# A change to a kernel

A Trainium2 kernel in raw Bass. Each change is traced through the code before it is run; then its result is given, and at the end why.

## The inputs

The reference program's inputs, by name, type and shape:

~~~text
x: float32 [4096, 128]
adj: float32 [4096, 4096]
L0_gnn_d_list: float32 [3, 4096]
L0_gnn_weight: float32 [128, 128]
L0_gnn_filt: float32 [3, 4096]
L0_gnn_bias: float32 [128]
L1_gnn_t: float32 [1]
L1_gnn_alpha: float32 [1]
L1_gnn_W: float32 [128, 128]
L1_gnn_b: float32 [128]
L2_gnn_W1: float32 [128, 128]
L2_gnn_b1: float32 [128]
L2_gnn_W2: float32 [128, 128]
L2_gnn_b2: float32 [128]
L3_gnn_W: float32 [128, 256]
L3_gnn_b: float32 [128]
~~~

## The kernel

This version passes the check below. Parts that the changes do not touch are left out, as marked.

~~~python
from contextlib import ExitStack
import concourse.bass as bass
from concourse import mybir
F32 = mybir.dt.float32
F16 = mybir.dt.float16
BF16 = mybir.dt.bfloat16
U32 = mybir.dt.uint32
ALU = mybir.AluOpType
ACT = mybir.ActivationFunctionType
AXX = mybir.AxisListType.X
P = 128
CHUNK = 512
# ... lines 13 to 42 left out
def gnn_kernel(nc, x, adj, d_list, w0, filt, bias0, alpha, w1, b1, wz, bz, w2, b2, w3, b3, out):
    N, D = x.shape
    JD = d_list.shape[0]
    KT = N // P
    NCH = N // CHUNK
    NAT_UNITS = KT // TPC
# ... lines 49 to 52 left out
    x_dram = [None, nc.dram_tensor("x1_scratch", [N, D], F32).ap(), nc.dram_tensor("x2_scratch", [N, D], F32).ap(),
              nc.dram_tensor("x3_scratch", [N, D], F32).ap()]
    x_dram[0] = x
    y_dram = nc.dram_tensor("y_scratch", [N, D], F32).ap()
    part_dram = nc.dram_tensor("part_scratch", [NCH, P, CHUNK], F32).ap()
    with ExitStack() as ctx:
# ... lines 59 to 62 left out
        def sem(name):
            return ctx.enter_context(nc.semaphore(name))
# ... lines 65 to 88 left out
        zT = yop[0][:, :, :, :].rearrange("p h t f -> p h (t f)")
        def res_rows(half, c0, chunks):
            held = yop[0][:, half, c0 * TPC:(c0 + chunks) * TPC, :].rearrange("p t f -> p (t f)")
            return held.bitcast(F32).rearrange("p (c t f) -> p c t f", c=chunks, t=TPC // 2)
        hT = sb("hT", [P, CHUNK], F32)
        xT = sb("xT", [P, CHUNK], F32)
        t_nat = sb("t_nat", [P, TPC, D], F32)
        xin = sb("xin", [P, TPC, D], F32)
        assert near_end + tile_elems <= region_elems
# ... lines 98 to 103 stand in the diff
        tiles = tiles + [region[:, near_end:near_end + tile_elems].rearrange("p (h n) -> p h n", h=2)]
        assert len(tiles) == TILE_SLOTS
        ident = sb("ident", [P, P], F32)
        w0_sb, wz_sb = (sb(n, [D, D], F32) for n in ("w0_sb", "wz_sb"))
        w2_sb = w0_sb
        wT = sb("wT", [D, 3, D], F32)
        ident16 = wT[:, 0, 0:D // 2].bitcast(BF16)
        bias = {k: sb(f"bias{k}", [P, D], F32) for k in (1, 2, 3)}
        bias[4], bias[5] = bias[2], bias[1]
# ... lines 113 to 122 left out
        dinv = sb("dinv", [P, KT], F32)
        dinv2 = inv_deg
        droot = dinv
        stats = sb("stats", [P, TPC, 6], F32)
        mv = sb("mv", [P, TPC, 2], F32)
        std = sb("std", [P, TPC], F32)
        rstd = sb("rstd", [P, TPC], F32)
# ... lines 130 to 137 left out
        S = bias[3][:, :].rearrange("p (t r) -> p t r", r=TOP)
# ... lines 139 to 143 left out
        pnat = ps("pnat", [P, TPC, D])
        pxT = ps("pxT", [P, CHUNK])
        setup_rows = pnat[:, 0, 0:JD * KT]
        def sq_bank(par):
            return pt[3][:, :].bitcast(BF16)[0:3, par * CHUNK:(par + 1) * CHUNK]
        wide = [acc[0][:, :], acc[1][:, :], pnat[:, :, :].rearrange("p t f -> p (t f)"), pxT[:, :]]
# ... lines 150 to 157 left out
        par_loaded, late_loaded, consts, ident_made = [sem(f"par_loaded{q}") for q in range(2)], sem("late_loaded"), sem("consts"), sem("ident_made")
        x0_loaded = [sem(f"x0_loaded{q}") for q in range(X_PARTS)]
        y0_ready = sem("y0_ready")
        setup_pe, setup_dve = sem("setup_pe"), sem("setup_dve")
        nat_loaded = [sem(f"nat_loaded{s}") for s in range(4)]
        rows_summed_act, rows_summed_dve = sem("rows_summed_act"), sem("rows_summed_dve")
        tr_done, high_done, low_done = sem("tr_done"), sem("high_done"), sem("low_done")
        stage_used = sem("stage_used")
        stage_stored = [[sem(f"stage_stored{s}_{part}") for part in range(len(STORES))] for s in range(2)]
        unit_loaded = [sem(f"unit_loaded{s}") for s in range(UPC)]
# ... lines 168 to 176 stand in the diff
        chain_dve, rows_closed = sem("chain_dve"), sem("rows_closed")
        chain_pool, S_scaled = sem("chain_pool"), sem("S_scaled")
        sq_ready, sqT_full, sqT_ready = sem("sq_ready"), sem("sqT_full"), sem("sqT_ready")
        near_full, near_copied, near_used = sem("near_full"), sem("near_copied"), sem("near_used")
        d2_ready, S_ready, deg_ready, root_ready = sem("d2_ready"), sem("S_ready"), sem("deg_ready"), sem("root_ready")
        dinv_ready, yhi_ready, yw_full, yw_ready = sem("dinv_ready"), sem("yhi_ready"), sem("yw_full"), sem("yw_ready")
        x2_loaded = [sem(f"x2_loaded{b}") for b in range(2)]
        y_stored = [sem(f"y_stored{b}") for b in range(2)]
        tile_loaded = [sem(f"tile_loaded{s}") for s in range(TILE_SLOTS)]
        tile_used = sem("tile_used")
        late_loaded_unit = [sem(f"late_loaded_unit{s}") for s in range(UPC)]
        late_used = sem("late_used")
        res_loaded = sem("res_loaded")
        gath_used, x3_used = sem("gath_used"), sem("x3_used")
        x3_loaded = [sem(f"x3_loaded{t}") for t in range(X3_BUFFERS)]
        gath_loaded = [sem(f"gath_loaded{t}") for t in range(TPC)]
        def nth(passes, p, c):
            return passes.index(p) * NCH + c + 1
        ALL = [0, 1, 2, 3, 4, 5]
# ... lines 196 to 203 stand in the diff
                  if KEPT + (u + 1) * UNIT > early_tiles(c)]
        def slot1(c, u):
            return LAST_SLOT1 if (c, u) == (NCH - 1, UPC - 1) else u
        def units1(slot):
            return [unit for unit in UNITS1 if slot1(*unit[:2]) == slot]
        def released1(k):
            c, u = UNITS1[k][:2]
            return (acc_full, nth(ALL, 1, c)) if u == UPC - 1 else (unit_used, used1(k))
        def used1(k):
# ... lines 213 to 220 left out
        def late_released(k):
            if ends_chunk(k):
                return acc_full, nth(ALL, *LATE[k][:2])
            return late_used, sum(1 for before in range(k + 1) if not ends_chunk(before))
        def late_loads(k):
            return LATE_SLOTS[:k + 1].count(LATE_SLOTS[k])
        def each_chunk(eng, body, unrolled=2):
            for c in range(unrolled):
                body(c, c % 2, c // 2)
            with eng.Fori(unrolled // 2, NCH // 2) as pair:
                body(pair * 2, 0, pair)
                body(pair * 2 + 1, 1, pair)
        def first(c):
            return isinstance(c, int) and c == 0
        def rows(t, c):
            return t[bass.ds(c * CHUNK, CHUNK), :].rearrange("(t p) f -> p t f", p=P)
        def per_row(v, c):
            return v[:, bass.ds(c * TPC, TPC)].unsqueeze(2).to_broadcast([P, TPC, D])
        def over_tiles(v):
            return v[:, :].unsqueeze(1).to_broadcast([P, TPC, D])
        PARAM_LOADS = [(t_nat[:, 0, :], w1), (t_nat[:, 1:3, :], w3.rearrange("o (h f) -> o h f", h=2)),
# ... lines 242 to 249 left out
        def _(sp):
            def load_natural(c, par, m):
                for u in range(NAT_UNITS):
                    s = u % 4
                    if not (isinstance(c, int) and c == 0 and u < 4):
                        before = c * NAT_UNITS + (u - 4) + 1
                        sp.wait_ge(tr_done, before * TPC)
                        sp.nop(nofuse=True)
                        sp.wait_ge(rows_summed_dve, before * ROW_PIECES)
                        sp.nop(nofuse=True)
                        sp.wait_ge(rows_summed_act, before * ROW_PIECES)
                    sp.dma_start(nat[s], adj[bass.ds(c * CHUNK, CHUNK), u * CHUNK:(u + 1) * CHUNK]
                                 .rearrange("(t p) k -> p t k", p=P)).then_inc(nat_loaded[s], 16)
                    if first(c) and u < X_PARTS:
# ... lines 264 to 266 left out
            each_chunk(sp, load_natural)
# ... lines 268 to 288 left out
            def stream(p):
                def units(c, par, m):
                    order = range(UPC)
                    if p == 2 and first(c):
                        order = sorted(order, key=lambda u: (UNITS1.index(units1(u)[-1]), u))
                    for u in order:
                        if p == 2 and first(c):
# ... lines 296 to 303 left out
                each_chunk(sp, units)
# ... lines 305 to 329 left out
            sp.wait_ge(yop_ready, nth(YOP, "y", NCH - 1))
# ... lines 331 to 336 left out
        def _(pool):
            pool.memset(ident[:, :], 0.0).then_inc(ident_made, 1)
            pool.memset(ones3[:, :], 0.0).then_inc(ident_made, 1)
            pool.memset(eps_ln[:, :], 1e-5).then_inc(consts, 1)
            pool.memset(eps_d2[:, :], 1e-10).then_inc(consts, 1)
            pool.memset(gath_all[:, :, :, :], 0.0).then_inc(consts, 1)
            pool.wait_ge(ident_made, 2)
            pool.memset(ones3[0:3, :], 1.0).then_inc(consts, 1)
            pool.affine_select(out=ident[:, :], in_=ident[:, :], compare_op=ALU.not_equal, fill=1.0, base=0,
                               pattern=[[-1, P]], channel_multiplier=1).then_inc(ident_made, 1)
            for dst, src in PARAM_LOADS[1::2]:
                pool.dma_start(dst, src).then_inc(par_loaded[1], 16)
            def store_units(c, par, m):
                for u in range(UPC):
                    s = (par * UPC + u) % 2
                    for part, (k0, k1) in enumerate(STORES):
                        pool.wait_ge(low_done, c * KT + KEPT + u * UNIT + k1)
                        pool.nop(nofuse=True)
                        cols = slice(k0 * 2 * CHUNK, k1 * 2 * CHUNK)
# ... lines 356 to 370 stand in the diff
                if c > 2:
# ... lines 372 to 380 stand in the diff
            def load_x2(g):
                pool.dma_start(x2_in[g % 2], rows(x_dram[2], g)).then_inc(x2_loaded[g % 2], 16)
            pool.wait_ge(acc_full, 4 * NCH)
            load_x2(0)
            load_x2(1)
            steps = [0]
            def step(ins):
                steps[0] = steps[0] + 1
                ins.then_inc(chain_pool, 1)
                pool.wait_ge(chain_pool, steps[0])
            def distances(g_tiles, g):
                pool.wait_ge(near_used, (g + 1) * TPC)
                step(nc.gpsimd.tensor_scalar(S[:, g_tiles, :], top8[:, g_tiles, 0:TOP], -2.0 / (Z_SCALE * Z_SCALE), None,
                                             ALU.mult))
                step(nc.gpsimd.tensor_tensor(S[:, g_tiles, :], S[:, g_tiles, :],
                                             sq[:, g_tiles].unsqueeze(2).to_broadcast([P, TPC, TOP]), ALU.add))
                nc.gpsimd.tensor_scalar(S[:, g_tiles, :], S[:, g_tiles, :], 0.0, None, ALU.max).then_inc(d2_ready, 1)
            def degree_sums(g_tiles, g):
                pool.wait_ge(S_ready, 2 * g + 2)
                step(nc.gpsimd.tensor_tensor(droot[:, g_tiles], rs[:, g_tiles], S[:, g_tiles, 0], ALU.add))
                for r in range(1, TOP):
                    last = nc.gpsimd.tensor_tensor(droot[:, g_tiles], droot[:, g_tiles], S[:, g_tiles, r], ALU.add)
                    if r < TOP - 1:
                        step(last)
                last.then_inc(deg_ready, 1)
            def scales(g_tiles, g):
                pool.wait_ge(dinv_ready, g + 1)
                nc.gpsimd.tensor_tensor(S[:, g_tiles, :], S[:, g_tiles, :], dinv2[:, g_tiles].unsqueeze(2)
                                        .to_broadcast([P, TPC, TOP]), ALU.mult).then_inc(S_scaled, 1)
            def low_y(g_tiles, g):
# ... lines 411 to 413 left out
                for t in range(TPC):
                    kt = g * TPC + t
                    last = nc.gpsimd.tensor_scalar(x2[:, t, :], x2[:, t, :], dinv2y[:, kt:kt + 1], None, ALU.mult)
                step(last)
                nc.gpsimd.tensor_tensor(yop[1][:, 1, g_tiles, :], x2, yop[1][:, 0, g_tiles, :], ALU.subtract
                                        ).then_inc(yop_ready, 1)
            for g in range(NCH):
# ... lines 421 to 423 left out
                pool.dma_start(rows(y_dram, g), yw[g % 2]).then_inc(y_stored[g % 2], 16)
                if g + 2 < NCH:
                    pool.wait_ge(yop_ready, nth(YOP, "y", g))
# ... lines 427 to 429 left out
            x2_rows = x_dram[2].rearrange("(c t p) f -> p t c f", p=P, t=TPC)
            for t in range(TPC):
                pool.dma_start(res_rows(t // 2, 0, NCH)[:, :, t % 2, :], x2_rows[:, t, :, :]).then_inc(res_loaded, 16)
            pool.wait_ge(near_used, KT)
            for b in range(2):
                pool.wait_ge(y_stored[b], 16 * NCH // 2)
            for c in range(NCH):
                for t in range(TPC):
                    if c > 0:
                        pool.wait_ge(gath_used, (c - 1) * TPC + t + 1)
                    for r in range(TOP):
                        pool.indirect_dma_start(gath[t][:, r, :], None, y_dram,
# ... lines 442 to 448 stand in the diff
                pool.dma_start(gath[c % X3_BUFFERS], rows(x_dram[3], c)).then_inc(x3_loaded[c % X3_BUFFERS], 16)
        def act_epilogue(act, p, c, par):
            n = nth(ALL, p, c)
            if p in (2, 5):
                act.wait_ge(xT_full, nth(XT, p, c))
                if not (p == 2 and isinstance(c, int) and c == 0):
                    act.wait_ge(nat_full, n - 1)
                act.wait_ge(hT_ready, n - 1)
                turned = late_turn if p == 5 else pxT
                nc.scalar.activation(xT[:, :], turned[:, :], ACT.Copy,
                                     scale=one_alpha[:, 0:1] if p == 2 else 1.0).then_inc(xT_ready, 1)
            if p in (0, 3, 4, 5) or (p == 1 and isinstance(c, int) and c < 2):
                act.wait_ge(acc_full, n)
                if not (p == 0 and isinstance(c, int) and c == 0):
                    act.wait_ge(nat_full, n - 1)
# ... lines 464 to 477 stand in the diff
                act.dma_start(dst, src).then_inc(par_loaded[0], 16)
            act.wait_ge(consts, 3)
            def split_high(c, par, m):
                for kt in range(KT):
                    g = c * KT + kt
                    act.wait_ge(tr_done, g + 1)
                    if kt < KEPT:
                        dst = kept[:, bass.ds(c, 1), kt, 0, :].rearrange("p c n -> p (c n)")
                    else:
                        u = (kt - KEPT) // UNIT
                        s = (par * UPC + u) % 2
                        if (kt - KEPT) % UNIT == 0 and not (isinstance(c, int) and c * UPC + u < 2):
# ... lines 490 to 493 left out
                        for part, (k0, k1) in enumerate(STORES):
                            if (kt - KEPT) % UNIT == k0 and not (isinstance(c, int) and c * UPC + u < 2):
# ... lines 496 to 498 left out
                    if kt % 2 == 1:
# ... lines 500 to 503 left out
                        if kt == 1 and not (isinstance(c, int) and c < 2):
                            act.wait_ge(rows_closed, c - 1)
                        if not (first(c) and u == 0):
                            act.wait_ge(rows_summed_act, n - 1)
                        discard = (xin, xout)[t // 2][:, :, :].rearrange("p t f -> p (t f)").bitcast(BF16)
                        nc.scalar.activation(discard[:, 0:CHUNK], nat[u % 4][:, t, :], ACT.Copy,
                                             accum_out=rs_part[par][:, u, t:t + 1]).then_inc(rows_summed_act, 1)
                    if kt == 7 and not first(c):
                        act_epilogue(act, 0, c - 1, 1 - par)
                    if kt == KT - 1 and not (isinstance(c, int) and c < 2):
                        act.wait_ge(part_full, c - 1)
                        if not isinstance(c, int) or c > 2:
# ... lines 516 to 519 left out
                        act.dma_start(part_dram[bass.ds(c, 1), :, :].rearrange("c p n -> (c p) n"), xT[:, :]
                                      ).then_inc(part_stored, 16)
            each_chunk(act, split_high, 4)
            act_epilogue(act, 0, NCH - 1, 1)
            act.wait_ge(deg_ready, 1)
            nc.scalar.activation(droot[:, :], rs[:, :], ACT.Sqrt).then_inc(root_ready, 1)
            for p in (1, 2):
                each_chunk(act, lambda c, par, m, p=p: act_epilogue(act, p, c, par))
            def copy_squares(c, par):
                act.wait_ge(sqT_full, c + 1)
# ... lines 530 to 535 stand in the diff
                    n = i * NCH + j
                    act.wait_ge(near_full, n + 1)
                    nc.scalar.activation(near[i % 2][:, j * CHUNK:(j + 1) * CHUNK], pt[n % NEAR_BANKS][:, :],
                                         ACT.Copy).then_inc(near_copied, 1)
            for c in range(4):
                third(c, c % 2, c // 2)
            with act.Fori(2, NCH // 2 - 1) as pair:
                third(pair * 2, 0, pair)
                third(pair * 2 + 1, 1, pair)
            third(NCH - 2, 0, NCH // 2 - 1)
# ... lines 546 to 593 left out
                    elif step_of == 2:
                        high_y(g)
                    else:
                        scale_yw(g)
            act.wait_ge(xT_ready, nth(XTS, 4, NCH - 1))
            for c in range(SUMS_AHEAD):
                act_epilogue(act, 4, c, None)
            for c in range(NCH):
                act_finish(act, 4, c)
                if c + SUMS_AHEAD < NCH:
# ... lines 604 to 610 stand in the diff
            def step(ins):
                count[0] = count[0] + 1
                ins.then_inc(chain_dve, 1)
                dve.wait_ge(chain_dve, count[0])
            steps_of = {}
            start_of = {}
            def counted(kind, c, body):
                if isinstance(c, int) and c == 0:
                    start_of[kind] = count[0]
                else:
                    count[0] = c * steps_of[kind] + start_of[kind]
                before = count[0]
                body()
                if isinstance(c, int) and c == 0:
                    steps_of[kind] = count[0] - before
            def close(kind, chunks=NCH):
                count[0] = start_of[kind] + chunks * steps_of[kind]
            def split(p, src, c):
                buf = yop[OPERAND[p + 1]]
# ... lines 630 to 636 stand in the diff
                dve.nop(nofuse=True)
                for t in range(TPC):
                    last = nc.vector.bn_aggr(mv[:, t, :], stats[:, t, :])
# ... lines 640 to 649 stand in the diff
            def residual_bias():
                dve.wait_ge(res_loaded, 16 * TPC)
                for half in range(2):
                    held = res_rows(half, 0, NCH).rearrange("p c t f -> p (c t) f")
                    step(nc.vector.tensor_tensor(held, held, bias[4][:, :].unsqueeze(1).to_broadcast([P, 2 * NCH, D]), ALU.add))
            def residual(c):
                dve.wait_ge(nat_full, nth(ALL, 4, c))
                for t in range(TPC):
                    half, within = divmod(t, TPC // 2)
                    held = res_rows(half, c, 1)[:, 0, within, :]
                    last = nc.vector.scalar_tensor_tensor(held, late_nat[:, t, :],
                                                          dinv2[:, c * TPC + t:c * TPC + t + 1], held, ALU.mult, ALU.add)
                last.then_inc(nat_read, 1)
            def mix_tile(c, t):
                dve.wait_ge(gath_loaded[t], 16 * TOP * (c + 1))
                step(nc.vector.tensor_tensor(gath[t], gath[t], S[:, c * TPC + t, :].unsqueeze(2)
                                             .to_broadcast([P, TOP, D]), ALU.mult))
                nc.vector.tensor_reduce(t_nat[:, t, :], gath[t].rearrange("p r f -> p f r"), AXX, ALU.add
                                        ).then_inc(gath_used, 1)
            def close_mix(c):
                dve.wait_ge(gath_used, (c + 1) * TPC)
                dve.wait_ge(nat_read, nth(ALL, 4, c))
                for half in range(2):
                    tiles_h = slice(half * TPC // 2, (half + 1) * TPC // 2)
                    last = nc.vector.tensor_tensor(t_nat[:, tiles_h, :], t_nat[:, tiles_h, :], res_rows(half, c, 1)[:, 0, :, :],
                                                   ALU.add)
# ... lines 676 to 682 stand in the diff
                    dve.wait_ge(acc_full, n)
                    dve.wait_ge(nat_full, n - 1)
                    nc.vector.scalar_tensor_tensor(hT[:, :], acc[par][:, :], alpha_acc[:, 0:1], xT[:, :], ALU.mult,
                                                   ALU.add).then_inc(hT_ready, 1)
                if p == 1 and not (isinstance(c, int) and c < 2):
                    dve.wait_ge(part_loaded, 16 * (c - 1))
                    dve.wait_ge(acc_full, n)
                    dve.wait_ge(nat_full, n - 1)
                    nc.vector.scalar_tensor_tensor(hT[:, :], acc[par][:, :], 1.0 / (A_SCALE * Y_SCALE[0]), xT[:, :],
# ... lines 692 to 699 stand in the diff
                if p in (2, 3):
                    factor = {2: inv_deg, 3: dinv}[p]
                    nc.vector.tensor_tensor(t_nat[:, :, :], pnat[:, :, :], per_row(factor, c), ALU.mult).then_inc(nat_read, 1)
                    dve.wait_ge(nat_read, n)
                    step(nc.vector.tensor_tensor(t_nat[:, :, :], t_nat[:, :, :], over_tiles(bias[p]), ALU.add))
                if p == 5:
                    nc.vector.tensor_tensor(t_nat[:, :, :], late_nat, over_tiles(bias[5]), ALU.add).then_inc(nat_read, 1)
                    dve.wait_ge(nat_read, n)
                if p == 5:
                    dve.wait_ge(x3_loaded[c % X3_BUFFERS], 16 * (c // X3_BUFFERS + 1))
                    step(nc.vector.scalar_tensor_tensor(t_nat[:, :, :], t_nat[:, :, :], 0.0, gath[c % X3_BUFFERS],
# ... lines 711 to 723 stand in the diff
                                                        ALU.mult, ALU.max))
                    dve.sem_inc(z_ready, 1)
                    step(nc.vector.tensor_tensor(xin[:, :, :], xout[:, :, :], xout[:, :, :], ALU.mult))
                    step(nc.vector.tensor_reduce(sq[:, bass.ds(c * TPC, TPC)], xin[:, :, :], AXX, ALU.add))
                    if not (isinstance(c, int) and c < 2):
                        dve.wait_ge(sqT_full, c - 1)
                    step(nc.vector.tensor_scalar(sq_rest[:, 0:TPC], sq[:, bass.ds(c * TPC, TPC)],
                                                 -0.5 * Z_SCALE * Z_SCALE, None, ALU.mult))
                    for k in range(3):
                        step(nc.vector.tensor_copy(sq_parts[par][:, :, k], sq_rest[:, 0:TPC]))
                        if k < 2:
                            step(nc.vector.tensor_tensor(sq_rest[:, 0:TPC], sq_rest[:, 0:TPC], sq_parts[par][:, :, k],
                                                         ALU.subtract))
                    dve.sem_inc(sq_ready, 1)
                    dve.wait_ge(xT_full, nth(XT, 3, c))
                    zh = zT[:, 0, bass.ds(c * CHUNK, CHUNK)]
                    step(nc.vector.tensor_scalar(zh, pxT[:, :], Z_SCALE, None, ALU.mult))
# ... lines 741 to 752 stand in the diff
                dve.wait_ge(x0_loaded[q], 16)
                step(nc.vector.tensor_scalar(yop[0][:, 0, tiles_q, :], x0[:, tiles_q, :], Y_SCALE[-1], None, ALU.mult))
                nc.vector.scalar_tensor_tensor(yop[0][:, 1, tiles_q, :], x0[:, tiles_q, :], Y_SCALE[-1],
                                               yop[0][:, 0, tiles_q, :], ALU.mult, ALU.subtract).then_inc(y0_ready, 1)
            def setup_products():
                for loaded in par_loaded:
                    dve.wait_ge(loaded, 16 * PARAMS // 2)
                step(nc.vector.tensor_tensor(hT[0:rows_j, P:2 * P], hT[0:rows_j, 0:P], hT[0:rows_j, P:2 * P], ALU.mult))
                step(nc.vector.tensor_tensor(hT[0:rows_j, 0:P], hT[0:rows_j, 0:P], hT[0:rows_j, P:2 * P], ALU.mult))
                dve.sem_inc(setup_dve, 1)
                nc.vector.tensor_scalar(one_alpha[:, :], alpha_c[:, :], -1.0, 1.0, ALU.mult, ALU.add).then_inc(setup_dve, 1)
                nc.vector.tensor_scalar(alpha_acc[:, :], alpha_c[:, :], 1.0 / (A_SCALE * Y_SCALE[1]), None,
                                        ALU.mult).then_inc(setup_dve, 1)
            def setup_copies():
                dve.wait_ge(setup_pe, 2)
                nc.vector.tensor_copy(wT[:, :, :], pxT[:, 0:3 * D].rearrange("p (w f) -> p w f", w=3)).then_inc(setup_dve, 1)
                nc.vector.tensor_reduce(scale[:, :], setup_rows.rearrange("p (j t) -> p t j", j=JD), AXX,
                                        ALU.add).then_inc(setup_dve, 1)
                dve.wait_ge(setup_dve, SETUP_DVE)
            y0_part(0)
            def scale_projected(c):
                dve.wait_ge(nat_full, nth(ALL, 0, c))
                nc.vector.tensor_tensor(t_nat[:, :, :], pnat[:, :, :], per_row(scale, c), ALU.mult).then_inc(nat_read, 1)
            def split_projected(c):
                dve.wait_ge(nat_read, nth(ALL, 0, c))
                split(0, t_nat[:, :, :], c)
            def split_low(c, par, m):
                for kt in range(KT):
# ... lines 781 to 788 left out
                    nc.vector.scalar_tensor_tensor(lo, pt[kt % 4][:, :], A_SCALE, hi, ALU.mult,
                                                   ALU.subtract).then_inc(low_done, 1)
                    if first(c) and kt in (4, 11, 18):
                        y0_part((4, 11, 18).index(kt) + 1)
                    if first(c) and kt == 7:
                        setup_products()
                    if first(c) and kt == 24:
                        setup_copies()
                    if kt % 2 == 0:
# ... lines 798 to 800 left out
                        nc.vector.tensor_reduce(rs_part[par][:, u, t:t + 1], nat[u % 4][:, t, :],
                                                AXX, ALU.add).then_inc(rows_summed_dve, 1)
                    if kt == 14 and not first(c):
                        scale_projected(c - 1)
                    if kt == 15 and not first(c):
                        counted(0, c - 1, lambda: split_projected(c - 1))
                dve.wait_ge(rows_summed_dve, (c + 1) * NAT_UNITS * ROW_PIECES)
                dve.wait_ge(rows_summed_act, (c + 1) * NAT_UNITS * ROW_PIECES)
                nc.vector.tensor_reduce(rs[:, bass.ds(c * TPC, TPC)], rs_part[par][:, :, :].rearrange("p u t -> p t u"),
                                        AXX, ALU.add).then_inc(rows_closed, 1)
            each_chunk(dve, split_low)
            scale_projected(NCH - 1)
            counted(0, NCH - 1, lambda: split_projected(NCH - 1))
            close(0)
            dve.wait_ge(rows_closed, NCH)
            dve.sem_inc(deg_ready, 1)
            step(nc.vector.tensor_scalar(inv_deg[:, :], rs[:, :], alpha_c[:, 0:1], one_alpha[:, 0:1], ALU.mult, ALU.add))
            step(nc.vector.tensor_scalar(zero_deg[:, :], inv_deg[:, :], 0.0, None, ALU.is_equal))
            step(nc.vector.tensor_tensor(inv_deg[:, :], inv_deg[:, :], zero_deg[:, :], ALU.add))
            step(nc.vector.reciprocal(inv_deg[:, :], inv_deg[:, :]))
            step(nc.vector.tensor_scalar(zero_deg[:, :], zero_deg[:, :], -1.0, 1.0, ALU.mult, ALU.add))
            step(nc.vector.tensor_tensor(inv_deg[:, :], inv_deg[:, :], zero_deg[:, :], ALU.mult))
# ... lines 823 to 829 stand in the diff
            step(nc.vector.tensor_copy(ident16, ident[:, :]))
            epilogues(3)
            def search(i):
                dve.wait_ge(near_copied, (i + 1) * NCH)
                step(nc.vector.max(top8[:, i, :], near[i % 2]))
                nc.vector.max_index(idx8(i), top8[:, i, :], near[i % 2]).then_inc(near_used, 1)
            def inverse(g):
                g_tiles = slice(g * TPC, (g + 1) * TPC)
                dve.wait_ge(root_ready, g + 2)
                step(nc.vector.reciprocal(dinv2[:, g_tiles], droot[:, g_tiles]))
                nc.vector.tensor_scalar(dinv2y[:, g_tiles], dinv2[:, g_tiles], Y_SCALE[3], None, ALU.mult
# ... lines 841 to 848 left out
            dve.wait_ge(late_loaded, 16 * LATE_PARAMS)
            for c in range(NCH):
                for t in range(TPC + 1):
                    if (c, t) == (0, 1):
                        residual_bias()
                    for ahead in RESIDUAL_AT.get((c, t), []):
                        residual(ahead)
                    if t < TPC:
                        mix_tile(c, t)
# ... lines 858 to 864 stand in the diff
            elif p == 4:
                pe.wait_ge(x2_loaded[c % 2], 16 * (c // 2 + 1))
# ... lines 867 to 874 stand in the diff
                    src = gath[buffer]
            if p == 4:
                pe.wait_ge(xT_ready, nth(XTS, 4, c) - 1)
                if c > 0:
                    pe.wait_ge(yw_ready, c)
            elif not first(c):
                if p == 3:
                    pe.wait_ge(zT_read, c)
                else:
                    pe.wait_ge(xT_ready, nth(XTS, p, c) - 1)
            elif p == 3:
                pe.wait_ge(xT_ready, nth(XTS, 2, NCH - 1))
            elif p == 5:
                pe.wait_ge(xT_ready, nth(XTS, 4, NCH - 1))
                pe.wait_ge(yw_ready, NCH)
            turned = late_turn if p >= 4 else pxT
            for t in range(TPC):
                last = nc.tensor.transpose(turned[:, t * P:(t + 1) * P], src[:, t, :], ident[:, :])
            last.then_inc(xT_full, 1)
        def pe_project(pe, p, c):
# ... lines 895 to 898 left out
            if not (p == 0 and first(c)):
                pe.wait_ge(nat_read, n - 1)
            into = late_nat if p >= 4 else pnat[:, :, :]
# ... lines 902 to 915 left out
                last = nc.tensor.matmul(util_nat[:, t, :], xT[:, t * P:(t + 1) * P], w2_sb[:, :], start=True, stop=True)
            last.then_inc(yw_full, 1)
        def pe_squares(pe, c, par):
            pe.wait_ge(sq_ready, c + 1)
            if not (isinstance(c, int) and c < 2):
                pe.wait_ge(sqT_ready, c - 1)
            for t in range(TPC):
                last = nc.tensor.transpose(sq_bank(par)[:, t * P:(t + 1) * P], sq_parts[par][:, t, :], ident16)
            last.then_inc(sqT_full, 1)
# ... lines 925 to 933 stand in the diff
            y = yop[OPERAND[p]]
            nc.tensor.matmul(into, y[:, 0, kt, :], high, start=(kt == first_tile), stop=False)
            nc.tensor.matmul(into, y[:, 0, kt, :], low, start=False, stop=False)
            return nc.tensor.matmul(into, y[:, 1, kt, :], high, start=False, stop=(kt == last_tile))
        @block.tensor
        def _(pe):
            pe.wait_ge(ident_made, 3)
            rows_j = JD * KT
            def setup_transposes():
                for loaded in par_loaded:
                    pe.wait_ge(loaded, 16 * PARAMS // 2)
                for k in range(3):
                    last = nc.tensor.transpose(pxT[:, k * D:(k + 1) * D], t_nat[:, k, :], ident[:, :])
# ... lines 947 to 954 left out
            def products_of(c, par, kt, between):
                hi, lo = stored(c, par, kt)
                pe.wait_ge(low_done, c * KT + kt + 1)
                if kt < early_tiles(c):
                    if kt % TPC == 0:
                        pe.wait_ge(yop_ready, nth(YOP, 0, kt // TPC))
# ... lines 961 to 969 left out
                if first(c) and kt % XT_PART == 0:
                    pe.wait_ge(y0_ready, kt // XT_PART + 1)
                if kt == 0 and not (isinstance(c, int) and c < 2):
# ... lines 973 to 983 left out
            def transposing_chunk(c, par, m):
                for kt in range(KT):
# ... lines 986 to 988 left out
                    if not (first(c) and kt < 4):
# ... lines 990 to 999 left out
                    elif not first(c):
# ... lines 1001 to 1005 left out
                    if first(c) and kt == 20:
                        setup_transposes()
                    if not first(c):
                        pe_epilogue_at(pe, kt, 0, c - 1)
                if first(c):
# ... lines 1011 to 1015 left out
            def product_pass(p, before):
                source = p - 1
                def chunk(c, par, m):
                    n = nth(ALL, p, c)
                    pe.wait_ge(hT_ready, n - 2)
                    for kt in range(KT):
# ... lines 1022 to 1024 left out
                        if first(c) and kt % TPC == 0:
                            pe.wait_ge(yop_ready, nth(YOP, source, kt // TPC))
# ... lines 1027 to 1032 left out
                                pe.wait_ge(unit_loaded[slot],
                                           16 * (units1(slot).index((c, u, (kt - KEPT) % UNIT)) + 1))
                            if p > 1 and (kt - KEPT) % UNIT == 0:
                                pe.wait_ge(unit_loaded[u], 16 * (len(units1(u)) + (p - 2) * NCH + c + 1))
                            hi, lo = (ring[slot][:, (kt - KEPT) % UNIT, h, :] for h in range(2))
                        last = products(p, acc[par][:, :], kt, hi, lo, start)
                        if kt == KT - 1:
                            last.then_inc(acc_full, 1)
                        elif kt >= KEPT and (kt - KEPT) % UNIT == UNIT - 1:
                            last.then_inc(unit_used, 1)
# ... lines 1043 to 1053 stand in the diff
                else:
                    each_chunk(pe, chunk)
            product_pass(1, 0)
            product_pass(2, 1)
            product_pass(3, 2)
            def closeness(i, columns):
                zh, zl = (zT[:, h, i * P:(i + 1) * P] for h in range(2))
                for j in columns:
                    n = i * NCH + j
                    cols = slice(j * CHUNK, (j + 1) * CHUNK)
# ... lines 1064 to 1075 left out
            pe_turn(pe, 3, NCH - 1)
# ... lines 1077 to 1083 left out
            def wide_products(kt):
                pe.wait_ge(yop_ready, nth(YOP, "y", kt // TPC))
# ... lines 1086 to 1097 left out
            for i in range(KT):
# ... lines 1099 to 1101 left out
                if g >= 0 and step_of == 0:
                    pe_turn(pe, 4, g)
# ... lines 1104 to 1107 left out
            for n, kt in enumerate(WIDE_REST):
                wide_products(kt)
                if n == 0:
                    pe_turn(pe, 4, NCH - 1)
# ... lines 1112 to 1142 left out
            def kept_column(kt):
                pe.wait_ge(yop_ready, nth(YOP, 4, kt // TPC))
# ... lines 1145 to 1149 left out
            def unit_columns(u, c):
                kts = range(KEPT + u * UNIT, KEPT + (u + 1) * UNIT)
                pe.wait_ge(yop_ready, nth(YOP, 4, kts[-1] // TPC))
# ... lines 1153 to 1161 left out
            pe_turn(pe, 5, 0, (0, 1))
            for c in range(WIDE5):
                chunk_columns(5, c, KEPT5[UPC], KEPT - 1).then_inc(acc_full, 1)
            def finish_chunk(c):
                pe_project(pe, 5, c)
                if c + 1 < NCH:
                    pe_turn(pe, 5, c + 1, ((c + 1) % X3_BUFFERS, (c + 1) // X3_BUFFERS + 1))
# ... lines 1169 to 1195 left out
~~~

## The check

Each version is built for the chip and then run in the instruction-level simulator with its race detector on. The run must end, and the outputs must be finite and agree with the reference within bounds. A version can fail by a data race, a semaphore race, a deadlock, NaN or inf, wrong values, a read of memory that it has not written, or a refusal by the build. The simulator fills memory that was never written with NaN and refuses most reads of bytes that still belong to an earlier tile.

## Change 1, to the kernel above

~~~diff
--- before.py
+++ after.py
@@ -98,6 +98,7 @@
         xout = sb("xout", [P, TPC, D], F32)
         gath_all = sb("gath_all", [P, TPC, TOP, D], F32)
         gath = [gath_all[:, t, :, :] for t in range(TPC)]
+        xins, xouts = [xin, gath_all[:, 0, :, :]], [xout, gath_all[:, 1, :, :]]
         sqT = gath_all[:, :, :, :].rearrange("p t r f -> p (t r f)").bitcast(BF16)
         tiles = tiles + [held[:, :, :].rearrange("p t f -> p (t f)").bitcast(F16).rearrange("p (h n) -> p h n", h=2)
                          for held in (xin, xout)]
@@ -168,9 +169,9 @@
         unit_used = sem("unit_used")
         acc_full, hT_ready, nat_full, nat_read = sem("acc_full"), sem("hT_ready"), sem("nat_full"), sem("nat_read")
         xT_full, xT_ready, zT_read = sem("xT_full"), sem("xT_ready"), sem("zT_read")
-        xin_loaded, xin_free = sem("xin_loaded"), sem("xin_free")
+        xin_loaded, xin_free = [sem(f"xin_loaded{b}") for b in range(2)], sem("xin_free")
         var_ready, std_ready, yop_ready = sem("var_ready"), sem("std_ready"), sem("yop_ready")
-        xout_ready, xout_stored = sem("xout_ready"), sem("xout_stored")
+        xout_ready, xout_stored = sem("xout_ready"), [sem(f"xout_stored{b}") for b in range(2)]
         z_ready = sem("z_ready")
         part_full, part_ready = sem("part_full"), sem("part_ready")
         part_stored, part_loaded = sem("part_stored"), sem("part_loaded")
@@ -196,8 +197,14 @@
         XT = [2, 3, 4, 5]
         XTS = [2, 4, 5]
         XIN = [1, 2, 4, 5]
-        XINL = [1, 2]
         YOP = [0, 1, 2, "y", 4]
+        PAIRS = NCH // 2
+        def stored_before(p, c, m):
+            if p <= 2:
+                return m if p == 1 else PAIRS + m
+            return 2 * PAIRS + c if p == 4 else 2 * PAIRS + NCH + c
+        def out_buffer(p, par):
+            return par if p in (1, 2) else 0
         def early_tiles(c):
             return c * TPC if c >= LATEST_EARLY else max(0, (c - 1) * TPC)
         UNITS1 = [(c, u, max(0, early_tiles(c) - KEPT - u * UNIT)) for c in range(NCH) for u in range(UPC)
@@ -356,15 +363,14 @@
                         pool.dma_start(at_dram[bass.ds(c, 1), u, :, cols].rearrange("c p n -> (c p) n"),
                                        stage_flat[s][:, cols]).then_inc(stage_stored[s][part], 16)
             each_chunk(pool, store_units)
-            def load_xin(p, source, c, first):
-                if not first:
-                    pool.wait_ge(xin_free, nth(XIN, p, c) - 1)
+            def load_xin(p, source, c, par):
+                if not (p == 1 and isinstance(c, int) and c < 2):
+                    pool.wait_ge(xin_free, nth(XIN, p, c) - 2)
                 pool.nop(nofuse=True)
-                pool.dma_start(xin[:, :, :], rows(source, c)).then_inc(xin_loaded, 16)
+                pool.dma_start(xins[par][:, :, :], rows(source, c)).then_inc(xin_loaded[par], 16)
             def residual_chunk(c, par, m):
-                if isinstance(c, int):
-                    pool.wait_ge(xout_stored, 16 * (nth(XIN, 1, 0) if c == 0 else nth(XIN, 1, NCH - 1)))
-                load_xin(2, x_dram[1], c, False)
+                pool.wait_ge(xout_stored[par], 16 * (m + 1) if isinstance(c, int) else 16 * PAIRS)
+                load_xin(2, x_dram[1], c, par)
             for c in range(NCH):
                 if c == 2:
                     pool.wait_ge(part_stored, 16 * (NCH - 2))
@@ -372,9 +378,12 @@
                     pool.wait_ge(hT_ready, nth(ALL, 1, c - 1))
                 if c >= 2:
                     pool.dma_start(xT[:, :], part_dram[c, :, :]).then_inc(part_loaded, 16)
-                load_xin(1, x_dram[0], c, c == 0)
+                load_xin(1, x_dram[0], c, c % 2)
             each_chunk(pool, residual_chunk)
-            pool.wait_ge(xout_stored, 16 * nth(XIN, 2, NCH - 1))
+            for b in range(2):
+                pool.wait_ge(xout_stored[b], 16 * 2 * PAIRS)
+            pool.wait_ge(yop_ready, nth(YOP, 2, NCH - 1))
+            pool.memset(gath_all[:, :, :, :], 0.0).then_inc(consts, 1)
             for dst, src in [(w2_sb[:, :], w2), (bias[4][:, :], b2.partition_broadcast(P)),
                              (bias[5][:, :], b3.partition_broadcast(P))]:
                 pool.dma_start(dst, src).then_inc(late_loaded, 16)
@@ -442,7 +451,7 @@
                                                 bass.IndirectOffsetOnAxis(ap=idx8(c * TPC + t)[:, r:r + 1], axis=0)
                                                 ).then_inc(gath_loaded[t], 16)
             pool.wait_ge(gath_used, NCH * TPC)
-            pool.wait_ge(xout_stored, 16 * nth(XIN, 4, NCH - 1))
+            pool.wait_ge(xout_stored[0], 16 * (2 * PAIRS + NCH))
             for c in range(NCH):
                 if c >= X3_BUFFERS:
                     pool.wait_ge(x3_used, c - X3_BUFFERS + 1)
@@ -464,14 +473,15 @@
                 nc.scalar.activation(hT[:, :], late_acc(p, c) if p >= 4 else acc[par][:, :], ACT.Copy,
                                      scale=1.0 / (A_SCALE * Y_SCALE[p - 1])).then_inc(hT_ready, 1)
             if p in (1, 2, 5):
-                act_finish(act, p, c)
-        def act_finish(act, p, c):
+                act_finish(act, p, c, par)
+        def act_finish(act, p, c, par=None):
             act.wait_ge(var_ready, nth(XIN, p, c))
             nc.scalar.activation(std[:, :], mv[:, :, 1], ACT.Sqrt, bias=eps_ln[:, 0:1]).then_inc(std_ready, 1)
             target = {1: x_dram[1], 2: x_dram[2], 4: x_dram[3], 5: out}[p]
             act.wait_ge(xout_ready, nth(XIN, p, c))
             act.nop(nofuse=True)
-            act.dma_start(rows(target, c), xout[:, :, :]).then_inc(xout_stored, 16)
+            b = out_buffer(p, par)
+            act.dma_start(rows(target, c), xouts[b][:, :, :]).then_inc(xout_stored[b], 16)
         @block.scalar
         def _(act):
             for dst, src in PARAM_LOADS[::2]:
@@ -530,6 +540,8 @@
                 nc.scalar.activation(sqT[0:3, bass.ds(c * CHUNK, CHUNK)], sq_bank(par), ACT.Copy).then_inc(sqT_ready, 1)
             def third(c, par, m):
                 act_epilogue(act, 3, c, par)
+                if isinstance(c, int) and c == 0:
+                    act.wait_ge(consts, 5)
                 copy_squares(c, par)
             def copy_near(i, columns):
                 for j in columns:
@@ -604,7 +616,7 @@
                     act_epilogue(act, 4, c + SUMS_AHEAD, None)
             for c in range(NCH):
                 act_epilogue(act, 5, c, None)
-            act.wait_ge(xout_stored, 16 * nth(XIN, 5, NCH - 1))
+            act.wait_ge(xout_stored[0], 16 * (2 * PAIRS + 2 * NCH))
         @block.vector
         def _(dve):
             count = [0]
@@ -630,7 +642,8 @@
                 hi, lo = buf[:, 0, bass.ds(c * TPC, TPC), :], buf[:, 1, bass.ds(c * TPC, TPC), :]
                 step(nc.vector.tensor_scalar(hi, src, Y_SCALE[p], None, ALU.mult))
                 nc.vector.scalar_tensor_tensor(lo, src, Y_SCALE[p], hi, ALU.mult, ALU.subtract).then_inc(yop_ready, 1)
-            def layernorm(p, c):
+            def layernorm(p, c, par=None, m=None):
+                b = out_buffer(p, par)
                 for t in range(TPC):
                     last = nc.vector.bn_stats(stats[:, t, :], t_nat[:, t, :])
                 step(last)
@@ -640,10 +653,10 @@
                 last.then_inc(var_ready, 1)
                 dve.wait_ge(std_ready, nth(XIN, p, c))
                 step(nc.vector.reciprocal(rstd[:, :], std[:, :]))
-                if not (p == 1 and isinstance(c, int) and c == 0):
-                    dve.wait_ge(xout_stored, 16 * (nth(XIN, p, c) - 1))
+                if not (p == 1 and isinstance(c, int) and c < 2):
+                    dve.wait_ge(xout_stored[b], 16 * stored_before(p, c, m))
                 for t in range(TPC):
-                    last = nc.vector.tensor_scalar(xout[:, t, :], t_nat[:, t, :], mv[:, t, 0:1], rstd[:, t:t + 1],
+                    last = nc.vector.tensor_scalar(xouts[b][:, t, :], t_nat[:, t, :], mv[:, t, 0:1], rstd[:, t:t + 1],
                                                    ALU.subtract, ALU.mult)
                 last.then_inc(xout_ready, 1)
                 dve.wait_ge(xout_ready, nth(XIN, p, c))
@@ -676,7 +689,7 @@
                 step(last)
                 layernorm(4, c)
                 split(4, xout[:, :, :], c)
-            def epilogue(p, c, par):
+            def epilogue(p, c, par, m=None):
                 n = nth(ALL, p, c)
                 if p == 2:
                     dve.wait_ge(xT_ready, nth(XTS, p, c))
@@ -692,8 +705,8 @@
                                                    ALU.mult, ALU.add).then_inc(hT_ready, 1)
                 dve.wait_ge(nat_full, n)
                 if p == 1:
-                    dve.wait_ge(xin_loaded, 16 * nth(XINL, p, c))
-                    nc.vector.tensor_tensor(t_nat[:, :, :], pnat[:, :, :], xin[:, :, :], ALU.add).then_inc(nat_read, 1)
+                    dve.wait_ge(xin_loaded[par], 16 * (stored_before(p, c, m) + 1))
+                    nc.vector.tensor_tensor(t_nat[:, :, :], pnat[:, :, :], xins[par][:, :, :], ALU.add).then_inc(nat_read, 1)
                     dve.wait_ge(nat_read, n)
                     dve.sem_inc(xin_free, 1)
                     step(nc.vector.tensor_tensor(t_nat[:, :, :], t_nat[:, :, :], over_tiles(bias[1]), ALU.add))
@@ -711,13 +724,13 @@
                                                         ALU.max, ALU.add))
                     dve.sem_inc(x3_used, 1)
                 if p == 2:
-                    dve.wait_ge(xin_loaded, 16 * nth(XINL, p, c))
-                    step(nc.vector.scalar_tensor_tensor(t_nat[:, :, :], t_nat[:, :, :], 0.0, xin[:, :, :],
+                    dve.wait_ge(xin_loaded[par], 16 * (stored_before(p, c, m) + 1))
+                    step(nc.vector.scalar_tensor_tensor(t_nat[:, :, :], t_nat[:, :, :], 0.0, xins[par][:, :, :],
                                                         ALU.max, ALU.add))
                     dve.sem_inc(xin_free, 1)
                 if p == 3:
                     if isinstance(c, int) and c == 0:
-                        dve.wait_ge(xout_stored, 16 * nth(XIN, 2, NCH - 1))
+                        dve.wait_ge(xout_stored[0], 16 * 2 * PAIRS)
                     else:
                         dve.wait_ge(xT_full, nth(XT, 3, c) - 1)
                     step(nc.vector.scalar_tensor_tensor(xout[:, :, :], t_nat[:, :, :], 0.1, t_nat[:, :, :],
@@ -741,12 +754,12 @@
                     nc.vector.scalar_tensor_tensor(zT[:, 1, bass.ds(c * CHUNK, CHUNK)], pxT[:, :], Z_SCALE, zh,
                                                    ALU.mult, ALU.subtract).then_inc(zT_read, 1)
                     return
-                layernorm(p, c)
+                layernorm(p, c, par, m)
                 if p == 2:
-                    step(nc.vector.tensor_tensor(t_nat[:, :, :], xout[:, :, :], per_row(dinv, c), ALU.mult))
+                    step(nc.vector.tensor_tensor(t_nat[:, :, :], xouts[par][:, :, :], per_row(dinv, c), ALU.mult))
                     split(2, t_nat[:, :, :], c)
                 elif p != LAST:
-                    split(p, xout[:, :, :], c)
+                    split(p, xouts[out_buffer(p, par)][:, :, :], c)
             rows_j = JD * KT
             def y0_part(q):
                 tiles_q = slice(q * XT_PART, (q + 1) * XT_PART)
@@ -823,7 +836,7 @@
             dve.wait_ge(root_ready, 1)
             step(nc.vector.reciprocal(dinv[:, :], droot[:, :]))
             def epilogues(p):
-                each_chunk(dve, lambda c, par, m: counted(p, c, lambda: epilogue(p, c, par)))
+                each_chunk(dve, lambda c, par, m: counted(p, c, lambda: epilogue(p, c, par, m)))
                 close(p)
             epilogues(1)
             epilogues(2)
@@ -858,7 +871,7 @@
                 close_mix(c)
             for c in range(NCH):
                 epilogue(5, c, None)
-        def pe_turn(pe, p, c, x3=None):
+        def pe_turn(pe, p, c, x3=None, par=None, m=None):
             if p == 3:
                 pe.wait_ge(z_ready, c + 1)
                 src = xout
@@ -867,8 +880,8 @@
                 src = x2_in[c % 2]
             else:
                 if p == 2:
-                    pe.wait_ge(xin_loaded, 16 * nth(XINL, p, c))
-                    src = xin
+                    pe.wait_ge(xin_loaded[par], 16 * (stored_before(p, c, m) + 1))
+                    src = xins[par]
                 else:
                     buffer, loads = x3
                     pe.wait_ge(x3_loaded[buffer], 16 * loads)
@@ -925,9 +938,9 @@
         TURN_AT = {2: 2, 3: 20}
         PROJECT_AT = {0: 11, 1: 4, 2: 10, 3: 3}
         SQUARES_AT = 26
-        def pe_epilogue_at(pe, kt, p, c):
+        def pe_epilogue_at(pe, kt, p, c, par=None, m=None):
             if TURN_AT.get(p) == kt:
-                pe_turn(pe, p, c)
+                pe_turn(pe, p, c, None, par, m)
             if PROJECT_AT[p] == kt:
                 pe_project(pe, p, c)
         def products(p, into, kt, high, low, first_tile=0, last_tile=KT - 1):
@@ -1043,11 +1056,11 @@
                         if not first(c):
                             if p == 1 and kt == KT - 1 and kt - start < PROJECT_AT[p]:
                                 pe_project(pe, p, c - 1)
-                            pe_epilogue_at(pe, kt - start, p, c - 1)
+                            pe_epilogue_at(pe, kt - start, p, c - 1, 1 - par, m - (1 - par))
                             if p == 3 and kt == SQUARES_AT:
                                 pe_squares(pe, c - 1, 1 - par)
                         else:
-                            pe_epilogue_at(pe, kt, before, NCH - 1)
+                            pe_epilogue_at(pe, kt, before, NCH - 1, 1, PAIRS - 1)
                 if p == 1:
                     for c in range(NCH):
                         chunk(c, c % 2, c // 2)
~~~

### Trace

1. The diff, hunk by hunk.
- `xins`, `xouts`: second buffers are views of `gath_all[:, 0]` and `gath_all[:, 1]`.
- `xin_loaded`, `xout_stored`: each becomes a list of two semaphores. `xin_free` stays single.
- `XINL` goes. `PAIRS`, `stored_before` and `out_buffer` are new.
- Pool: `load_xin` takes `par` and waits `nth - 2`; `residual_chunk` waits per buffer; after the residual loop come two waits, a `yop_ready` wait and a second memset of `gath_all` incrementing `consts`.
- Pool's x3 wait and ACT's final wait use `xout_stored[0]`.
- `act_finish` takes `par`; `third` waits `consts` 5 at chunk 0.
- DVE `layernorm` and `epilogue` take `par, m`.
- PE `pe_turn` and `pe_epilogue_at` take `par, m`.

2. Shapes. `xouts[1]` is `[P, TOP, D]` while stores use `[P, TPC, D]`. Is TOP equal to TPC? `S` views the D columns of `bias[3]` as `(t r)` and is indexed by all KT tiles. Four y0 parts and `kt == 24` fit KT = 32. D = 128 follows from the square transposes, so TOP = 4. `rows(...)` of 512 rows gives TPC = 4. The p = 5 path already puts `rows(x_dram[3], c)` into a `gath` slot. The views match. With N = 4096, NCH = 8 and PAIRS = 4. No SBUF is added; a few semaphores are.

3. First write into the borrowed memory. Pool clears `gath_all` at the start, and chunk 1 of pass 1 loads `xins[1]` with no `xin_free` wait. Can the DMA overtake the memset? The memset's increment is the third on `consts`. ACT does `act.wait_ge(consts, 3)` before `split_high`; DVE's low halves follow from ACT's high halves; Pool's `store_units` waits `low_done` before reaching the load loop. The load is therefore ordered after the memset through ACT and DVE. The same chain covers DVE's first write of `xouts[1]`. ACT's `discard` goes only to `xin` and `xout`, so it does not touch the new views.

4. Pass 1 loads. Chunks 0 and 1 go unwaited to buffers 0 and 1. Chunk 2 waits `xin_free` 3 - 2 = 1, which chunk 0's read gives. Chunk 7 waits 6, given by chunk 5, the earlier user of buffer 1. DVE waits `xin_loaded[par]` at 16*(m+1): chunk 0 needs 16 on [0], chunk 3 (m = 1) needs 32 on [1], chunk 7 needs 64 on [1]. Two DMAs never share a semaphore in flight: the next load of a buffer needs a free that DVE posts only after its full count. This keeps the Trainium skill's rule of one completion semaphore per in-flight slot.

5. Pass 2 loads. Chunk 0 waits `xin_free` 9 - 2 = 7, posted after pass 1 chunk 6 read buffer 0. Chunk 1 waits 8. Chunk 4 waits 11, which is pass 2 chunk 2. Is the DRAM source ready? For integer chunks the wait is 16*(0+1) on `xout_stored[par]`, exactly the store of chunk 0 or 1. In the loop it is 16*PAIRS = 64, all pass 1 stores of that parity, chunk c among them. A pass 2 store cannot fill that count early, because DVE writes that buffer in pass 2 only after 64 or more.
PE also reads `xins[par]`. Does `xin_free` cover that? DVE's pass 2 epilogue begins with `dve.wait_ge(xT_ready, nth(XTS, p, c))`; ACT posts it after `xT_full`, which PE posts on its last transpose. The free follows both readers.

6. PE indices. In chunk c the previous chunk is passed as `1 - par, m - (1 - par)`. For c = 1: par 0, m = 0. For c = 2 (par 0, m = 1): par 1, m = 0. For an odd loop chunk: par 0, m = pair. The last chunk is turned in pass 3 with `NCH - 1, 1, PAIRS - 1`: par 1, m = 3, wait 16*(4+3+1) = 128 on `xin_loaded[1]`, which had four loads in each pass. This agrees. Pass 3 ignores `m`.

7. Output buffer. DVE waits `xout_stored[b]` at 16*stored_before. Pass 1 chunk 2 waits 16 on [0]; chunk 7 waits 48 on [1]; pass 2 chunk 0 waits 64; chunk 7 waits 16*7 = 112. Each is the count of earlier stores on that buffer. Pass 4 uses buffer 0 only and waits 16*(8 + c); pass 5 waits 16*(16 + c). Pool's x3 wait is 16*16, ACT's last 16*24 = 384. All agree. ACT uses the same `par` through its lambda, and `par=None` for passes 4 and 5 gives buffer 0. The store follows `xout_ready`, so it reads finished data.
The skipped wait for `c < 2` changes no `step` count, so the totals kept by `counted` hold.

8. Pass 3 reuses `xout` and `xin`. At chunk 0 DVE waits `xout_stored[0]` at 128, all eight stores of buffer 0. DVE does not write `xouts[1]` in pass 3. `xin` is overwritten by DVE after DVE's own completed reads and after PE's, as step 5 showed.

9. The second memset. `sqT` aliases `gath_all`, whose rows 3 and up are expected to be zero. Can Pool clear while someone still reads? The `xout_stored[b]` waits at 128 cover every store from the buffers. `yop_ready` at nth(YOP, 2, 7) = 24 is DVE's last pass 2 split, posted after the `step` reading `xouts[1]` and after its read of `xins[1]`. PE's reads precede that. All former users are ordered.
Can ACT write `sqT` before the clear? `consts` gets four increments at the start (`eps_ln`, `eps_d2`, `gath_all`, `ones3`), so 5 is met only by the new memset. ACT waits for it before `copy_squares` at chunk 0, and later chunks follow on ACT. PE's reads of squares come from that ACT copy.

10. Cycle? Pool's waits need ACT's pass 2 stores and DVE's pass 2 split. ACT issues its pass 2 epilogues before `third`, and its `consts` wait comes after `act_epilogue(act, 3, 0, ...)`, whose inputs do not need the clear. DVE may stall meanwhile, but Pool waits only on pass 2. No cycle.

11. After the clear. The late loads into `bias[1]`, `bias[2]` and `w2_sb` follow waits at least as strong as before. `load_x2` and the residual rows read x2 from DRAM after Pool saw both store counts at 128. `xouts[1]` is not used in passes 4 and 5, so gathers into `gath` meet no access through it there.

12. Left out: the SP lines that load tiles over `xin` and `xout`, and whether any omitted line still names the semaphores now in lists. The printed lines show none.

13. Weighing. Counts agree on both buffers at first, middle and last trips, and every user of the borrowed memory is ordered against both memsets. The riskiest new access is the second `gath_all` memset against DVE's last reads and ACT's first `sqT` write; `pool.wait_ge(yop_ready, nth(YOP, 2, NCH - 1))` and `act.wait_ge(consts, 5)` close it. The forecast is that the version passes.

Verdict before the run: it passes the check (chance of passing: 89 in 100).

### Result

The version passed the check. It also gave the right result on a Trainium2 chip.

## Why change 1 passed

A near version failed with a data race:

~~~text
RaceCondition: Single-core race (core 0)
WRITE(gath_all) without proper synchronization with prior op READ(gath_all) which is DVE instruction #737, but this WRITE is only synchronized with DVE instructions through #736.
Prior Instruction I-5472 : DVE TensorTensor out=[dt.float32@t_nat_set:[[512, 128], [1, 512]]] in=[dt.float32@gath_all_set+512:[[2048, 128], [1, 512]], dt.float32@dinv_set:R[DVE_tmp_5473][[32, 128], [1, 4], [0, 128]]] op=AluOpType.mult  update:S[chain_dve]++1
Current Instruction I-1399 :  PL Memset wait:S[xout_stored1]>=128 out=[dt.float32@gath_all_set:[[2048, 128], [1, 2048]]] mode=Const constant=0  update:S[consts]++1
~~~

From that version to this one:

~~~diff
--- before.py
+++ after.py
@@ -198,5 +198,4 @@
         XTS = [2, 4, 5]
         XIN = [1, 2, 4, 5]
-        XINL = [1, 2]
         YOP = [0, 1, 2, "y", 4]
         PAIRS = NCH // 2
@@ -384,4 +383,5 @@
             for b in range(2):
                 pool.wait_ge(xout_stored[b], 16 * 2 * PAIRS)
+            pool.wait_ge(yop_ready, nth(YOP, 2, NCH - 1))
             pool.memset(gath_all[:, :, :, :], 0.0).then_inc(consts, 1)
             for dst, src in [(w2_sb[:, :], w2), (bias[4][:, :], b2.partition_broadcast(P)),
~~~

The easiest place to break is the second `pool.memset(gath_all[:, :, :, :], 0.0)`, because `xouts[1]` is a view of `gath_all` with two kinds of reader at the end of pass 2. ACT's store DMA reads it, and so does DVE's `step(nc.vector.tensor_tensor(t_nat[:, :, :], xouts[par][:, :, :], per_row(dinv, c), ALU.mult))`. Both start from `xout_ready`, and nothing makes the store finish after the DVE read.

Pool's waits on `xout_stored[b]` for 128 therefore cover the stores only. The near version had just those. Its message names the Memset waiting `xout_stored1` >= 128 against DVE instruction #737, a TensorTensor mult reading `gath_all_set+512` and `dinv_set`, ordered only through #736. Offset 512 is slot 1, which is `xouts[1]`.

The added `pool.wait_ge(yop_ready, nth(YOP, 2, NCH - 1))` closes it. The last split of pass 2 posts that count, after a `step` in which DVE waits for the multiply's own increment of `chain_dve`. The rule, from the message, is that a write must be ordered after each prior read; another reader's completion does not do this where nothing orders that reader after the first. On the ACT side, `act.wait_ge(consts, 5)` keeps the first `sqT` copy behind the clear. The other hunk line only drops the unused `XINL`.

The trace in hindsight. The forecast was right. Step 9 decided it: it separated the stores from DVE's reads and closed the latter with the `yop_ready` wait. Its numbers recount: 24 = 2*8 + 7 + 1, 128 = 16*8, and four early increments of `consts`, so 5 needs the new memset. Steps 4 to 7 recount as well. 

Step 2 inferred D, TOP, TPC and N; the message's 512 and 2048 element rows and its [1, 4] step agree with D = 128 and four slots, and 128 on `xout_stored1` with NCH = 8. Step 12 left the unprinted tile loads over `xin` and `xout` open; the pass shows no fault there in the simulator.

To carry over. When a buffer is placed in memory that a later instruction clears, list every reader of the buffer and find a wait that covers each; the store's completion semaphore does not cover a compute engine reading the same bytes where nothing orders the store after that read.
